# Head-interleaved column order for the q/k projection weights, rotary products in that order, and a threefold DRAM staging of the turned q/k parts placed with two wide DMAs each

A Trainium2 kernel in raw Bass, reviewed for correctness before it was run.

## The reference

~~~python
import numpy as np
import jax
import jax.numpy as jnp
def _softmax(x, axis=-1):
    return jax.nn.softmax(x, axis=axis)
def _gelu(x):
    return jax.nn.gelu(x, approximate=True)
def _silu(x):
    return jax.nn.silu(x)
def _sigmoid(x):
    return jax.nn.sigmoid(x)
def _layernorm(x, axis=-1, eps=1e-05):
    m = jnp.mean(x, axis=axis, keepdims=True)
    v = jnp.var(x, axis=axis, keepdims=True)
    return (x - m) / jnp.sqrt(v + eps)
def _scatter_add(tgt, idx, src, axis=0):
    return tgt.at[idx].add(src)
def _segment_sum(src, seg, n):
    return jax.ops.segment_sum(src, seg, n)
kernel_name = 'mk_sandwich_d1_jaxref_r4_190b6e'
def setup_inputs(seed: int=0):
    np.random.seed(seed)
    _w = jnp.asarray
    def _L0_attn_setup():
        import jax, jax.numpy as jnp
        import numpy as np
        H = 16
        def rotate_half(x):
            x1 = x[..., ::2]
            x2 = x[..., 1::2]
            return jnp.concatenate((-x2, x1), axis=-1)
        def rope_cache(n, hd):
            freqs = 10000.0 ** (-jnp.arange(0, hd, 2, dtype=jnp.float32) / hd)
            angles = jnp.arange(n, dtype=jnp.float32)[:, None] * freqs
            sin = jnp.sin(angles)
            cos = jnp.cos(angles)
            sin = jnp.stack([sin, sin], axis=-1).reshape(n, hd)
            cos = jnp.stack([cos, cos], axis=-1).reshape(n, hd)
            return (sin, cos)
        key = jax.random.key(seed)
        k1, k2, k3 = jax.random.split(key, 3)
        dim, inner = (256, 256)
        x = jax.random.normal(k1, (2, 512, dim), dtype=jnp.float32)
        w_qkv = jax.random.normal(k2, (dim, 3 * inner), dtype=jnp.float32) * dim ** (-0.5)
        w_out = jax.random.normal(k3, (inner, dim), dtype=jnp.float32) * inner ** (-0.5)
        b_out = jnp.zeros((dim,), dtype=jnp.float32)
        return {'x': x, 'w_qkv': w_qkv, 'w_out': w_out, 'b_out': b_out}
    _L0_attn_in = _L0_attn_setup()
    def _L0_ffn_setup():
        import jax, jax.numpy as jnp
        import numpy as np
        TOP_K = 2
        key = jax.random.key(seed)
        ks = jax.random.split(key, 7)
        B, L, D, H, E, S = (2, 512, 256, 128, 16, 512)
        s = lambda fan_in: (1.0 / np.sqrt(fan_in)).astype(np.float32)
        return {'x': jax.random.normal(ks[0], (B, L, D), jnp.float32), 'gate_w': jax.random.normal(ks[1], (E, D), jnp.float32) * s(D), 'w1': jax.random.normal(ks[2], (E, H, D), jnp.float32) * s(D), 'w2': jax.random.normal(ks[3], (E, D, H), jnp.float32) * s(H), 'sfc1': jax.random.normal(ks[4], (S, D), jnp.float32) * s(D), 'sfc2': jax.random.normal(ks[5], (S, D), jnp.float32) * s(D), 'sfc3': jax.random.normal(ks[6], (D, S), jnp.float32) * s(S)}
    _L0_ffn_in = _L0_ffn_setup()
    _d = {'L0_attn_x': _L0_attn_in['x'], 'L0_attn_w_qkv': _L0_attn_in['w_qkv'], 'L0_attn_w_out': _L0_attn_in['w_out'], 'L0_attn_b_out': _L0_attn_in['b_out'], 'L0_ffn_gate_w': _L0_ffn_in['gate_w'], 'L0_ffn_w1': _L0_ffn_in['w1'], 'L0_ffn_w2': _L0_ffn_in['w2'], 'L0_ffn_sfc1': _L0_ffn_in['sfc1'], 'L0_ffn_sfc2': _L0_ffn_in['sfc2'], 'L0_ffn_sfc3': _L0_ffn_in['sfc3']}
    _x0 = _d['L0_attn_x']
    _d['L0_attn_x'] = jax.random.normal(jax.random.fold_in(jax.random.key(seed), 1), (8, 512, 256), dtype=_x0.dtype)
    del _x0
    return _d
def reference(L0_attn_x, L0_attn_w_qkv, L0_attn_w_out, L0_attn_b_out, L0_ffn_gate_w, L0_ffn_w1, L0_ffn_w2, L0_ffn_sfc1, L0_ffn_sfc2, L0_ffn_sfc3):
    def _L0_attn_ref(x, w_qkv, w_out, b_out):
        import jax, jax.numpy as jnp
        import numpy as np
        H = 16
        def rotate_half(x):
            x1 = x[..., ::2]
            x2 = x[..., 1::2]
            return jnp.concatenate((-x2, x1), axis=-1)
        def rope_cache(n, hd):
            freqs = 10000.0 ** (-jnp.arange(0, hd, 2, dtype=jnp.float32) / hd)
            angles = jnp.arange(n, dtype=jnp.float32)[:, None] * freqs
            sin = jnp.sin(angles)
            cos = jnp.cos(angles)
            sin = jnp.stack([sin, sin], axis=-1).reshape(n, hd)
            cos = jnp.stack([cos, cos], axis=-1).reshape(n, hd)
            return (sin, cos)
        b, n, dim = x.shape
        qkv = x @ w_qkv
        q, k, v = jnp.split(qkv, 3, axis=-1)
        heads = lambda t: t.reshape(b, n, H, -1).transpose(0, 2, 1, 3)
        q, k, v = (heads(q), heads(k), heads(v))
        hd = q.shape[-1]
        sin, cos = rope_cache(n, hd)
        q = q * cos + rotate_half(q) * sin
        k = k * cos + rotate_half(k) * sin
        scale = hd ** (-0.5)
        dots = jnp.einsum('bhid,bhjd->bhij', q, k) * scale
        attn = jax.nn.softmax(dots, axis=-1)
        out = jnp.einsum('bhij,bhjd->bhid', attn, v)
        out = out.transpose(0, 2, 1, 3).reshape(b, n, H * hd)
        return out @ w_out + b_out
    def _L0_ffn_ref(x, gate_w, w1, w2, sfc1, sfc2, sfc3):
        import jax, jax.numpy as jnp
        import numpy as np
        TOP_K = 2
        B, L, D = x.shape
        E = gate_w.shape[0]
        shared = jnp.einsum('bls,ds->bld', jax.nn.silu(jnp.einsum('bld,sd->bls', x, sfc1)) * jnp.einsum('bld,sd->bls', x, sfc2), sfc3)
        logits = jnp.einsum('bld,ed->ble', x, gate_w)
        top_w, top_idx = jax.lax.top_k(logits, TOP_K)
        top_w = jax.nn.softmax(top_w, axis=-1)
        xf = x.reshape(-1, D)
        T = xf.shape[0]
        idx = top_idx.reshape(T, TOP_K)
        wk = top_w.reshape(T, TOP_K)
        dispatch = jnp.zeros((T, E), xf.dtype).at[jnp.arange(T)[:, None], idx].add(wk)
        h = jax.nn.silu(jnp.einsum('td,ehd->teh', xf, w1))
        moe = jnp.einsum('teh,te,edh->td', h, dispatch, w2)
        return moe.reshape(B, L, D) + shared
    x = L0_attn_x
    x = x + _layernorm(_L0_attn_ref(_layernorm(x, axis=-1), L0_attn_w_qkv, L0_attn_w_out, L0_attn_b_out), axis=-1)
    x = x + _layernorm(_L0_ffn_ref(_layernorm(x, axis=-1), L0_ffn_gate_w, L0_ffn_w1, L0_ffn_w2, L0_ffn_sfc1, L0_ffn_sfc2, L0_ffn_sfc3), axis=-1)
    return x
_drawn_inputs = setup_inputs
def setup_inputs(seed=0):
    import zlib
    import numpy as np
    out = dict(_drawn_inputs(seed))
    spreads = {'L0_attn_b_out': (0.0, 0.1)}
    factors = {}
    for name, (base, spread) in spreads.items():
        noise = np.random.default_rng([zlib.crc32(name.encode()), seed]).standard_normal(out[name].shape)
        drawn = base * np.exp(spread * noise) if base else spread * noise
        out[name] = jnp.asarray(drawn.astype(out[name].dtype))
    for name, factor in factors.items():
        out[name] = (out[name] * factor).astype(out[name].dtype)
    return out
~~~

## The kernel before

This version passed the check below.

Parts that the change does not touch are left out, as marked.

~~~python
import math
import concourse.bass as bass
from concourse import mybir
from contextlib import ExitStack
B, N, D, H, HD = 8, 512, 256, 16, 16
P = 128
QT = N // P
DC = D // P
GH = 4
ROW = D + 2
PADS = 2 * B * N
NT = B * QT
E, HID = 16, 128
S = 512
SC = S // P
TILES = 2 * NT + E
REGION = NT * P + P
RECORDS = E * REGION + E * P
W1, W2 = 0, E * DC * HID
S1 = W2 + E * D
S2, S3 = S1 + DC * S, S1 + 2 * DC * S
ALL = S3 + SC * D
CHUNKS = ALL // N + 2
NG = H // GH
NGT = B * NG
EPS = 1e-5
# ... lines 27 to 30 left out
ALU = mybir.AluOpType
ACT = mybir.ActivationFunctionType
AX = mybir.AxisListType
def attention(nc, ctx, x_in, w_qkv, cos_in, sin_in, ident_in, turns, rows_in, split, later_weights, X, O_rows, ident, pad,
              banks, held_parts, qk, v_first, halves, norm_parts, ahead):
    def sb(name, shape, dt=F32):
        return ctx.enter_context(nc.sbuf_tensor(name, shape, dt))
    def sem(name):
        return ctx.enter_context(nc.semaphore(name))
# ... lines 40 to 47 left out
    O = O_rows[:, :, 0:D]
    qk_raw = [sb(f"qk_raw{i}", [P, 2 * D]) for i in range(2)]
    scratch = sb("scratch", [P, QT * D])
    xn = scratch[:, :].rearrange("p (t d) -> p t d", d=D)
    rope_a, rope_b = scratch[:, 0:2 * D], scratch[:, 2 * D:4 * D]
    v_aug = [v_first, sb("v_aug1", [P, QT, H, 2 * HD])]
    turned_hi = [sb(f"turned_hi{k}", [P, N], F32R) for k in "qk"]
    turned_lo = [sb(f"turned_lo{k}", [P, N], F32R) for k in "qk"]
    q_st = [sb(f"q_st{i}", [P, 4, N], F32R) for i in range(3)]
    k_st = [sb(f"k_st{i}", [P, 4, N], F32R) for i in range(3)]
    probs_all = sb("probs", [P, 4, 2, N])
    probs = [[probs_all[:, 2 * k + p, :, :] for p in range(2)] for k in range(2)]
    w_raw = probs_all[:, 0:2, :, :].rearrange("p a b n -> p (a b n)")[:, 0:DC * 3 * D].rearrange("p (c n) -> p c n", c=DC)
    turned = turns[0:4 * N, :].rearrange("(j k c p a) d -> j k c p (a d)", j=2, k=2, c=2, a=2)
    negmax = [sb(f"negmax{i}", [P, QT, GH]) for i in range(2)]
    parts = sb("parts", [P, GH, 2, QT])
    part_r = sb("part_r", [P, QT, GH], F32R)
    max_rows = sb("max_rows", [GH * 2 * QT, P], F32R)
    turned_av, o_blocks = sb("turned_av", [P, N]), sb("o_blocks", [P, N // 32, 32])
    rden = sb("rden", [P, N // 32])
    score, ring, av, misc = banks[0], banks[1:3], banks[3], banks[4]
    DOUBLE = NGT * 8 - 14
    def score_of(R):
        return ring[0] if R > DOUBLE and R % 2 else score
    held = sem("held")
    filled, x_first, x_second, x_third, x_rest, w_loaded, tables = (
# ... lines 74 to 90 left out
    FIRST_CHUNK = 2
    chunk_at = lambda G: G - FIRST_CHUNK if 0 <= G - FIRST_CHUNK < CHUNKS else None
    LEAD = 14
    ROUNDS = [(G, r) for G in range(-5, NGT) for r in range(8)]
    TAIL = [(NGT, r) for r in range(4)]
# ... lines 96 to 104 left out
    AHEAD_OF_ROUNDS = [
# ... lines 106 to 108 left out
    LAST_AHEAD = (-2, 3)
    FIRST_BY_VECTOR = (1, 2, 3)
    def copied(b, t):
        return b * QT + t + 1 - len(FIRST_BY_VECTOR) * min(b, 1)
    STEADY = {(0, 1): ("v", 4, 0), (0, 5): ("v", 4, 1), (0, 7): ("turn", 4, 0), (1, 1): ("turn", 3, 1), (1, 5): ("xt", 7, 0),
# ... lines 114 to 117 left out
            return ("m", G + 1, 0) if 0 <= G + 1 < NGT else None
        if (G % NG, r) not in STEADY:
            return None
        what, ahead, n = STEADY[G % NG, r]
        b = (G + ahead) // NG
        if not 1 <= b < B or b == 1 and what in ("xt", "qk"):
            return None
        return (what, 2 * b + n // 2, n % 2) if what == "turn" else (what, b, n)
    MISC = [(G, r, misc_at(G, r)) for G, r in ROUNDS if misc_at(G, r)]
    MISC_BEFORE = {now[2]: before[2] for before, now in zip(MISC, MISC[1:])}
    def number(Gn, p, t):
        return Gn * 8 + p * 4 + t
    def rope_products(engine, t, raw, a, b, done):
        heads = lambda x: x.rearrange("p (h d) -> p h d", d=HD)
        src = heads(raw)
        c = cos[:, t, :].unsqueeze(1).broadcast_to([P, 2 * H, HD])
        engine.tensor_tensor(heads(a), src, c, ALU.mult).then_inc(done, 1)
        for half in range(2):
            cols = slice(8 * half, 8 * half + 8)
            engine.tensor_tensor(heads(b)[:, :, cols], src[:, :, 1 - half::2],
                                 sin[:, t, cols].unsqueeze(1).broadcast_to([P, 2 * H, 8]), ALU.mult).then_inc(done, 1)
    def wait_placed(engine, J, kind):
        engine.wait_ge(placed[kind], 16 * 6 * (J + 1))
    def operands(G, p):
        return (st[G // 2 % 3][:, G % 2 * 2 + p, :] for st in (q_st, k_st))
    def norm_at(G):
        b = (G + 8) // NG
        return b if G % NG == 0 and 2 <= b < B else None
    def place(engine, J, kind):
        engine.wait_ge(stored[kind], 32 * (J + 1))
        if J >= 3:
            engine.wait_ge(sc_ps, (J - 3) * 32 + 32)
        st = (q_st, k_st)[kind][J % 3]
        for off, part in ((0, 0), (16, 1 - kind), (32, kind)):
            heads = turned[J % 2, kind, part].rearrange("(h a d) n -> a d h n", a=2, d=HD)
            for a in range(2):
                engine.dma_start(st[64 * a + off:64 * a + off + HD, :, :].bitcast(F32), heads[a]).then_inc(placed[kind], 16)
    def sync_engine(sp):
        sp.dma_start(X[:, 0:QT, :], x_v[:, 0:QT, :]).then_inc(x_first, 16)
        sp.dma_start(w_raw[:, :, :], w_v).then_inc(w_loaded, 16)
        sp.dma_start(ident[:, :], ident_in).then_inc(tables, 16)
        sp.dma_start(cos[:, :, :], cos_in.rearrange("(t p) d -> p t d", p=P)).then_inc(tables, 16)
        sp.dma_start(sin[:, :, :], sin_in.rearrange("(t p) d -> p t d", p=P)).then_inc(tables, 16)
        sp.dma_start(X[:, QT:2 * QT, :], x_v[:, QT:2 * QT, :]).then_inc(x_second, 16)
        experts_t, w_out, gate_t, b_out = later_weights
        split_v = split.rearrange("c p a k r -> c k p a r")
        def load_chunk(c):
            if c > 1:
                sp.wait_ge(chunk_out[c % 2], 32 * (c // 2))
            if c < CHUNKS - 2:
                sp.dma_start(chunk[c % 2], experts_t[:, c * N:(c + 1) * N]).then_inc(chunk_in[c % 2], 16)
            elif c == CHUNKS - 2:
                heads = w_out.rearrange("(a g d) f -> g a d f", a=2, d=HD)
                for g in range(GH):
                    sp.dma_start(chunk[c % 2][32 * g:32 * g + 32, :], heads[g]).then_inc(chunk_in[c % 2], 16)
            else:
                sp.dma_start(chunk[c % 2][:, 0:D], gate_t).then_inc(chunk_in[c % 2], 16)
                sp.dma_start(chunk[c % 2][:, D:2 * D], b_out[None, :].broadcast_to([P, D])).then_inc(chunk_in[c % 2], 16)
        def store_chunk(c):
            sp.wait_ge(chunk_low, c + 1)
            for k, src in enumerate((chunk_hi[c % 2].bitcast(F32), chunk[c % 2])):
                sp.dma_start(split_v[c, k], src.rearrange("p (a r) -> p a r", r=P)).then_inc(chunk_out[c % 2], 16)
        def store(J, kind):
            for part, (src, done) in enumerate(((turned_hi, high_done), (turned_lo, low_done))):
                sp.wait_ge(done, J * 2 + kind + 1)
                sp.dma_start(turned[J % 2, kind, part], src[kind][:, :].bitcast(F32)).then_inc(stored[kind], 16)
        def place_maxima(G):
            sp.wait_ge(mt_done, G + 1)
            for p in range(2):
                for a in range(2):
                    i = 2 * p + a
                    sp.dma_start(q_st[G // 2 % 3][64 * a + 48:64 * a + 50, G % 2 * 2 + p, :].bitcast(F32),
                                 max_rows[2 * QT * i:2 * QT * (i + 1), :].bitcast(F32)).then_inc(max_placed[G % 2], 16)
        sp.wait_ge(consts, 1)
        for i in range(3):
            for st, rows in ((q_st, zero_rows), (k_st, one_rows)):
                for a in range(2):
                    sp.dma_start(st[i][64 * a + 48:64 * a + 64, :, :].bitcast(F32),
                                 rows.unsqueeze(1).broadcast_to([HD, 4, N])).then_inc(rows_set, 16)
        sp.wait_ge(rows_set, 16 * 12)
        for b in range(2, 5):
            sp.dma_start(X[:, b * QT:(b + 1) * QT, :], x_v[:, b * QT:(b + 1) * QT, :]).then_inc(x_third, 16)
        for kind in range(2):
            store(0, kind)
        place(sp, 0, 0)
        for kind in range(2):
            store(1, kind)
        place(sp, 1, 0)
        wait_placed(sp, 0, 1)
        place(sp, 1, 1)
        for G in range(-1, NGT):
            turn, b = G % NG, (G + NG) // NG
            if turn == 1 and 1 <= b < B:
                store(2 * b, 1)
                place(sp, 2 * b, 0)
            if turn == 2 and 1 <= b < B:
                store(2 * b + 1, 0)
            if 0 <= G + 1 < NGT:
                place_maxima(G + 1)
            if G == -1:
                for b in range(5, B):
                    sp.dma_start(X[:, b * QT:(b + 1) * QT, :], x_v[:, b * QT:(b + 1) * QT, :]).then_inc(x_rest, 16)
            if turn == 1 and 1 <= b < B:
                place(sp, 2 * b, 1)
            if chunk_at(G - 1) is not None:
                store_chunk(chunk_at(G - 1))
            if chunk_at(G) is not None:
                load_chunk(chunk_at(G))
            if turn == 2 and 1 <= b < B:
                store(2 * b + 1, 1)
                place(sp, 2 * b + 1, 0)
                place(sp, 2 * b + 1, 1)
            if turn == 0 and 1 <= b < B:
                store(2 * b, 0)
            if G == NGT - 4:
                for i in range(2):
                    sp.wait_ge(chunk_out[i], 32 * (CHUNKS // 2))
                sp.wait_ge(v_ps, 2 * B)
                sp.wait_ge(turn_ps, 4 * B)
                sp.wait_ge(av_ps, (B - 1) * NG * QT)
                ahead["sync"](sp)
            if G == 0:
                sp.dma_start(rows_in[E * REGION:, :].rearrange("(s p) d -> p s d", p=P), pad[:, :].unsqueeze(1).broadcast_to([P, E, ROW])).then_inc(filled, 16)
        sp.wait_ge(filled, 16)
    def gpsimd_engine(pool):
        ahead["constants"]()
        nc.gpsimd.memset(pad[:, 0:D + 1], 0.0)
# ... lines 245 to 270 left out
        def max_split(Gn):
# ... lines 272 to 277 left out
            pool.wait_ge(nm_hi, Gn + 1)
            nc.gpsimd.tensor_copy(part(0), part_r[:, :, :].bitcast(F32)).then_inc(nm_done, 1)
            nc.gpsimd.tensor_tensor(part(1), maxima, part_r[:, :, :].bitcast(F32), ALU.subtract).then_inc(nm_done, 1)
        def chunk_rest(c):
            pool.wait_ge(chunk_high, c + 1)
            nc.gpsimd.tensor_tensor(chunk[c % 2], chunk[c % 2], chunk_hi[c % 2].bitcast(F32), ALU.subtract).then_inc(chunk_low, 1)
        pool.wait_ge(tables, 48)
        row_scale(0)
# ... lines 286 to 314 left out
    def scalar_engine(act):
        def a_job(b, what, n, bank=misc):
            if what == "xt":
                act.wait_ge(xt_ps, b * DC + n + 1)
                if b > 0 and n == 0:
                    act.wait_ge(v_ps, b * 2)
                nc.scalar.copy(xt_hi[:, n, :], bank[:, :]).then_inc(xth_done, 1)
            if what == "qk":
                act.wait_ge(qk_ps, b * QT + n + 1)
                if b * QT + n > 1:
                    act.wait_ge(qk_done, b * QT + n - 1)
                nc.scalar.copy(qk_raw[n % 2][:, :], bank[:, :]).then_inc(qk_out, 1)
            if what == "v":
                act.wait_ge(v_ps, b * 2 + n + 1)
                if b > 1 and n == 0:
                    act.wait_ge(av_ps, (b - 1) * NG * QT)
                nc.scalar.copy(v_aug[b % 2][:, 2 * n:2 * n + 2, :, 0:HD].rearrange("p t h d -> p (t h) d"),
                               bank[:, :].rearrange("p (h d) -> p h d", d=HD)).then_inc(v_done, 1)
        def turned_high(J, kind, bank=misc):
            act.wait_ge(turn_ps, J * 2 + kind + 1)
            if J > 0:
                act.wait_ge(stored[kind], 32 * J)
            nc.scalar.copy(turned_hi[kind][:, :], bank[:, :]).then_inc(high_done, 1)
        def misc_job(what, Gm, p):
            if what == "turn":
                turned_high(Gm, p)
            elif what == "m":
                act.wait_ge(mt_ps, Gm + 1)
                if Gm > 0:
                    act.wait_ge(max_placed[(Gm - 1) % 2], 64 * ((Gm - 1) // 2 + 1))
                nc.scalar.copy(max_rows[:, :], misc[0:GH * 2 * QT, 0:P]).then_inc(mt_done, 1)
            else:
                a_job(Gm, what, p)
        def operand_done():
            act.wait_ge(v_ps, 2 * B)
            act.wait_ge(o_done, 2 * DC)
        act.wait_ge(w_loaded, 16)
        nc.scalar.copy(w_hi[:, :, :], w_raw[:, :, :]).then_inc(w_hi_done, 1)
        act.wait_ge(ones_v, 1)
        for what, b, n, place_of in AHEAD_OF_ROUNDS[:-1]:
            if what == "turn":
                if (b, n) == (1, 0):
                    place(act, 0, 1)
                turned_high(b, n, places[place_of])
            elif what != "qk" or b > 0 or n not in FIRST_BY_VECTOR:
                a_job(b, what, n, places[place_of])
        for G, r in ROUNDS:
            if G >= 0:
                R = G * 8 + r
                before = G * QT + r // 2 - 1
                if before > 0:
                    act.wait_ge(av_ps, before)
                for a in range(2):
                    act.wait_ge(sc_ps, R * 2 + a + 1)
                    nc.scalar.activation(probs[r // 2 % 2][r % 2][:, a, :], score_of(R)[:, a, :], ACT.Exp,
                                         scale=HD ** -0.5).then_inc(exp_done, 1)
            if misc_at(G, r):
                misc_job(*misc_at(G, r))
# ... lines 373 to 375 left out
            if r == 2 and chunk_at(G - 1) is not None:
                c = chunk_at(G - 1)
                act.wait_ge(chunk_in[c % 2], 16 * (c // 2 + 1 + (0, 3, 1)[max(c - CHUNKS + 3, 0)]))
                nc.scalar.copy(chunk_hi[c % 2], chunk[c % 2]).then_inc(chunk_high, 1)
            ahead["scalar"](act, G, r, operand_done)
    def vector_engine(dve):
# ... lines 382 to 391 left out
        def norm_apply(b, t):
# ... lines 393 to 398 left out
            nc.vector.tensor_scalar(xn[:, t, :], X[:, b * QT + t, :], meanvar[:, t, 0:1], rstd[:, t:t + 1],
                                    ALU.subtract, ALU.mult).then_inc(xn_done, 1)
        def xt_low(b, c, bank=misc):
            dve.wait_ge(xth_done, b * DC + c + 1)
            nc.vector.tensor_tensor(xt_lo[:, c, :], bank[:, :], xt_hi[:, c, :].bitcast(F32),
                                    ALU.subtract).then_inc(xtl_done, 1)
        def turned_low(J, kind, bank=misc):
            dve.wait_ge(high_done, J * 2 + kind + 1)
            nc.vector.tensor_tensor(turned_lo[kind][:, :], bank[:, :], turned_hi[kind][:, :].bitcast(F32),
                                    ALU.subtract).then_inc(low_done, 1)
        def row_max(Gn, p, t):
            dve.wait_ge(nat_ps, number(Gn, p, t) + 1)
# ... lines 411 to 414 left out
        def turn_values(Gn):
# ... lines 416 to 419 left out
            dve.wait_ge(av_read, Gn + 1)
            nc.vector.reciprocal(rden[:, :], turned_av[:, HD::2 * HD]).then_inc(rden_done, 1)
        def normalise(Gn):
            half = Gn % 2
# ... lines 424 to 426 left out
            nc.vector.tensor_tensor(
                o_blocks[:, :, half * HD:(half + 1) * HD],
                turned_av[:, :].rearrange("p (q j) -> p q j", j=2 * HD)[:, :, 0:HD],
                rden[:, :].unsqueeze(2).broadcast_to([P, N // 32, HD]), ALU.mult).then_inc(on_done, 1)
        def turn_back(Gn):
            b, c = Gn // NG, Gn % NG // 2
            dve.wait_ge(on_done, Gn + 1)
            if Gn == NGT - NG + 1:
                dve.wait_ge(chunk_out[1], 32 * (CHUNKS // 2))
            nc.vector.transpose(turned_rows(O, b, c), o_blocks[:, :, :].rearrange("p (a q) j -> p a (q j)", a=2)).then_inc(o_done, 1)
        dve.wait_ge(x_first, 16)
        for t in range(QT):
            norm_stats(0, t)
        norm_aggregate(0)
        dve.wait_ge(w_hi_done, 1)
        nc.vector.tensor_tensor(w_lo[:, :, :], w_raw[:, :, :], w_hi[:, :, :].bitcast(F32),
                                ALU.subtract).then_inc(w_split, 1)
        for t in range(QT):
            norm_apply(0, t)
        for c in range(DC):
            xt_low(0, c, places[c])
        dve.wait_ge(x_second, 16)
        for t in range(QT):
            norm_stats(1, t)
        norm_aggregate(1)
        dve.wait_ge(tables, 48)
        for i, t in enumerate(FIRST_BY_VECTOR):
            dve.wait_ge(qk_ps, t + 1)
            if i > 1:
# ... lines 456 to 496 left out
    def tensor_engine(pe):
# ... lines 498 to 565 left out
        def scores(G, p, kt, a):
            R = G * 8 + kt * 2 + p
# ... lines 568 to 583 left out
            if kt == 0:
                pe.wait_ge(v_done, b * 2 + 1)
                if G == 0:
                    pe.wait_ge(qk_out, copied(1, 3))
                if G > 0:
                    pe.wait_ge(av_read, G)
            if kt == QT // 2:
                pe.wait_ge(v_done, b * 2 + 2)
            for i in range(GH):
                last = nc.tensor.matmul(av[32 * i:32 * i + 32, :], v_aug[b % 2][:, kt, g * GH + i, :],
                                        probs[kt % 2][i // 2][:, i % 2, :], start=kt == 0, stop=kt == QT - 1)
            last.then_inc(av_ps, 1)
        pe.wait_ge(w_hi_done, 1)
        pe.wait_ge(tables, 48)
        pe.wait_ge(xn_done, QT)
        def job_ahead(what, b, n, place_of):
            if what == "qk" and b == 0 and n == 0:
                pe.wait_ge(w_split, 1)
            if what == "xt" and b == 1:
                pe.wait_ge(v_done, n + 1)
            if what == "turn":
                turn_job(b, n, places[place_of])
            else:
                a_job(b, what, n, places[place_of])
        for job in AHEAD_OF_ROUNDS[:-1]:
            job_ahead(*job)
        for G, r in ROUNDS:
            if 0 <= G < NGT:
                scores(G, r % 2, r // 2, 0)
            if natural_at(G, r):
# ... lines 614 to 620 left out
            if (G, r) == LAST_AHEAD:
                job_ahead(*AHEAD_OF_ROUNDS[-1])
            ahead["tensor"](pe, G, r, lambda: pe.wait_ge(max_done, NGT * 8))
        attend(NGT - 1, QT - 1)
    return sync_engine, gpsimd_engine, scalar_engine, vector_engine, tensor_engine
# ... lines 626 to 647 left out
def feed_forward(nc, ctx, iota_in, upper_in, split, rows_in, rows_out, out, X, O_rows, ident, pad, before):
    def sb(name, shape, dt=F32):
        return ctx.enter_context(nc.sbuf_tensor(name, shape, dt))
    def sem(name):
        return ctx.enter_context(nc.semaphore(name))
    def live(b):
        return 0 <= b < B
    O = O_rows[:, :, 0:D]
# ... lines 656 to 663 left out
    with ExitStack() as for_attention:
        qk = [for_attention.enter_context(nc.sbuf_tensor(f"qk{i}", [P, QT, 2 * D], F32)) for i in range(2)]
        v_first = for_attention.enter_context(nc.sbuf_tensor("v_aug0", [P, QT, H, 2 * HD], F32))
    shared = sb("shared", [P, (ALL - S1) // P, 2, P], F32R)
    wide_bank = lambda name: ctx.enter_context(nc.psum_tensor(name, [P, 2, N], F32))
    banks = [wide_bank("scores"), wide_bank("ring0"), wide_bank("ring1")]
    banks += [ctx.enter_context(nc.psum_tensor(x, [P, N], F32)) for x in ("av", "misc")]
# ... lines 671 to 676 left out
    split_v = split.rearrange("c p a k r -> p c a k r")
    def part(T, c0, n):
        return [T[:, c0 // P:(c0 + n) // P, k, :].rearrange("p a r -> p (a r)") if n == P else
                T[:, c0 // P:(c0 + n) // P, k, :] for k in range(2)]
# ... lines 681 to 686 left out
    ROWS = [0, 2, 4, 6, 7, 1, 3, 5]
    EARLY = 5
# ... lines 689 to 696 left out
    WO, GW, BIAS = 0, DC * D, DC * D + DC * P
    LAST = B + 1
# ... lines 699 to 703 left out
    RING = {job: n for n, job in enumerate(ring_jobs())}
    RING_AT = ring_jobs()
# ... lines 706 to 711 left out
    def early(m):
        return 0 <= m < EARLY * SC
    def operand_free(engine, b):
        if b == B - 1:
            engine.wait_ge(proj_s, 2 * B)
        else:
            if b > 1:
                engine.wait_ge(gate_s, b - 1)
            if b % 2 == 0 and b > 0:
                engine.wait_ge(g_s, b // 2 * SC)
    def ring_free(pe, job):
        n = RING[job]
# ... lines 724 to 780 left out
    def rows_high(act, b):
        if not live(b):
            return
        if b > 0:
            act.wait_ge(proj_s, 2 * b)
        nc.scalar.copy(projected_rows(0), operand_rows(b)).then_inc(oh_s, 1)
    def rows_low(dve, b):
        if not live(b):
            return
        dve.wait_ge(oh_s, b + 1)
        nc.vector.tensor_tensor(projected_rows(1), operand_rows(b), projected_rows(0).bitcast(F32), ALU.subtract).then_inc(ol_s, 1)
    def high(act, b):
        for c in range(DC):
            act.wait_ge(xt_s, b * DC + c + 1)
            if c == 0:
                operand_free(act, b)
            nc.scalar.copy(operand(b)[0][:, c, :], ring_of(("xt", b, c))[:, :]).then_inc(xh_s, 1)
    def second_norm(act, s):
        act.wait_ge(nmr_s, 2 * s + 2)
# ... lines 800 to 802 left out
    def low(dve, b):
        hi, lo = operand(b)
        for c in range(DC):
            dve.wait_ge(xh_s, b * DC + c + 1)
            nc.vector.tensor_tensor(lo[:, c, :], ring_of(("xt", b, c))[:, :], hi[:, c, :].bitcast(F32), ALU.subtract).then_inc(xl_s, 1)
    def statistics(dve, s, i, source, to):
        n = 2 * s + i
# ... lines 810 to 823 left out
    def residual_rows(dve, s):
        dve.wait_ge(pow_s, s + 1)
        for t in range(QT):
            nc.vector.scalar_tensor_tensor(X[:, s * QT + t, :], bank_y[t // 2][:, t % 2 * D:(t % 2 + 1) * D], rstd[:, t:t + 1],
                                           X[:, s * QT + t, :], ALU.mult, ALU.add).then_inc(z1_s, 1)
        nc.vector.tensor_tensor(shift[:, s * QT:(s + 1) * QT], meanvar[0][:, :, 0], rstd[:, :], ALU.mult).then_inc(nmr_s, 1)
    def second_statistics(dve, s):
        dve.wait_ge(z1_s, (s + 1) * QT)
# ... lines 832 to 834 left out
    def scale_of_mean(dve, s):
# ... lines 836 to 838 left out
        nc.vector.scalar_tensor_tensor(nmr[:, :], meanvar[1][:, :, 0], -1.0, result[:, 0, :],
                                       ALU.mult, ALU.mult).then_inc(nmr_s, 1)
    def ahead_sync(sp):
        sp.dma_start(small.rearrange("p (c a) k r -> p c a k r", a=SC).bitcast(F32), split_v[:, CHUNKS - 2:CHUNKS]).then_inc(small_in, 16)
# ... lines 843 to 854 left out
    def ahead_scalar(act, G, r, operand_done):
        if (G, r) == (NGT - 3, 5):
            operand_done()
            nc.scalar.copy(ident_r[:, :], ident[:, :]).then_inc(masks, 1)
            rows_high(act, 0)
        if (G, r) == (NGT - 1, 1):
# ... lines 861 to 883 left out
    with ExitStack() as sub:
        sbt = lambda name, shape, dt=F32: sub.enter_context(nc.sbuf_tensor("a_" + name, shape, dt))
# ... lines 886 to 967 left out
        def scalar(act):
# ... lines 969 to 973 left out
            def hidden(m):
                act.wait_ge(h_s, m + 1)
                if m > 1:
                    act.wait_ge(y_s, m - 1)
                nc.scalar.copy(h_hi[m % 2][:, :], silu[m % 2][:, :]).then_inc(hh_s, 1)
            def keep(i):
                b = ROWS[i]
                act.wait_ge(y_s, i * SC + SC)
                for h in range(2):
                    act.wait_ge(first_rows[h], 32 * (b + 1))
                    act.wait_ge(copied[h], 32 * (b + 1))
                    at = b * QT + 2 * h
                    nc.scalar.copy(O[:, at:at + 2, :], bank_s[h][:, :].rearrange("p (t d) -> p t d", d=D)).then_inc(kept_s, 1)
            def logits_out(b):
                act.wait_ge(gate_s, b + 1)
                if b > 0:
                    act.wait_ge(lg_s, b)
                nc.scalar.copy(lt[:, :], ring_of(("gate", b, 0))[0:E, :]).then_inc(lt_s, 1)
            second_norm(act, 0)
            act.wait_ge(consts_in, 32)
            nc.scalar.copy(upper_r[:, :], upper[:, :]).then_inc(masks, 1)
            nc.scalar.activation(ones_r[:, :], upper[:, :], ACT.Copy, scale=0.0, bias=1.0).then_inc(masks, 1)
            for s in range(1, LAST + 1):
# ... lines 997 to 1018 left out
        def vector(dve):
            def multiply(m):
                dve.wait_ge(silu_s, m + 1)
                dve.wait_ge(g_s, m + 1)
                nc.vector.tensor_tensor(silu[m % 2][:, :], silu[m % 2][:, :], bank_g[:, :], ALU.mult).then_inc(h_s, 1)
            def hidden_low(m):
                dve.wait_ge(hh_s, m + 1)
                nc.vector.tensor_tensor(h_lo[m % 2][:, :], silu[m % 2][:, :], h_hi[m % 2][:, :].bitcast(F32), ALU.subtract).then_inc(hl_s, 1)
            def best_two(b):
                bank_l = ring_of(("l", b, 0))
# ... lines 1029 to 1034 left out
                dve.wait_ge(ratio_s, b + 1)
                nc.vector.tensor_tensor(power[:, 1, :], top[:, :, 1], top[:, :, 0], ALU.subtract).then_inc(gap_s, 1)
                for t in range(QT):
                    last = nc.vector.max_index(topi[:, t, :], top[:, t, :], bank_l[:, t * E:(t + 1) * E])
# ... lines 1039 to 1059 left out
            def two_weights(b):
# ... lines 1061 to 1065 left out
                dve.wait_ge(inverse_s, b + 1)
                nc.vector.tensor_tensor(second, result[:, 1, :], first, ALU.mult).then_inc(wts_s, 1)
            def slot_rows(b):
                if not live(b):
# ... lines 1070 to 1072 left out
                nc.vector.tensor_tensor(chosen[:, :, :].rearrange("p (t k) e -> p t k e", k=2),
                                        hot[b % 2][:, :, :].rearrange("p (t k) e -> p t k e", k=2),
                                        rank.unsqueeze(2).broadcast_to([P, QT, 2, E]), ALU.mult).then_inc(table_s, 1)
                dve.wait_ge(table_s, 2 * b + 1)
                nc.vector.tensor_reduce(slots[:, :], chosen[:, :, :], AX.X, ALU.add).then_inc(table_s, 1)
                dve.wait_ge(table_s, 2 * b + 2)
                nc.vector.scalar_tensor_tensor(tiles(slots_i, b).rearrange("p t k -> p (t k)"), ids[:, :, :].rearrange("p t k -> p (t k)"), float(REGION),
                                               slots[:, :], ALU.mult, ALU.add).then_inc(slot_s, 1)
            chain = [0]
            def after(instruction):
# ... lines 1083 to 1085 left out
            def counts():
                dve.wait_ge(total_s, 1)
                after(nc.vector.tensor_copy(total[:, :], ring_of(("total", 0, 0))[:, 0:E]))
                nc.vector.scalar_tensor_tensor(counts_i[:, :], iota[0:1, :], float(REGION), total[0:1, :], ALU.mult, ALU.add).then_inc(counts_s, 1)
            def ends():
                after(nc.vector.tensor_tensor(wide[:, :, :], total[:, :].unsqueeze(2).broadcast_to([P, E, NT]),
# ... lines 1092 to 1098 left out
            def owners():
# ... lines 1100 to 1103 left out
                after(nc.vector.tensor_reduce(passed_sum[:, :], passed[:, :, :], AX.X, ALU.add))
                nc.vector.tensor_scalar(owner[:, 0:1], passed_sum[:, 0:1], float(E - 1), float(D // P), ALU.min, ALU.mult).then_inc(table_s, 1)
                nc.vector.scalar_tensor_tensor(owner[:, 1:2], step, float(P), passed_sum[:, 1:2], ALU.mult, ALU.add).then_inc(table_s, 1)
            def tables():
                dve.wait_ge(turned_s, 1)
# ... lines 1109 to 1151 left out
        def tensor(pe):
            def gate(b):
# ... lines 1154 to 1157 left out
                ring_free(pe, ("gate", b, 0))
                products(nc, ring_of(("gate", b, 0))[:, :], [(part(small, GW + c * P, P), (hi[:, c, :], lo[:, c, :])) for c in range(DC)]).then_inc(gate_s, 1)
            def logits(b):
                if not live(b):
# ... lines 1162 to 1181 left out
            def first(m):
# ... lines 1183 to 1188 left out
                if m > 0:
                    pe.wait_ge(silu_s, m)
                products(nc, bank_a[:, :], [(weight(S1 + c * S + n * P, P), turned[c]) for c in range(DC)]).then_inc(a_s, 1)
                if m > 0:
                    pe.wait_ge(h_s, m)
                products(nc, bank_g[:, :], [(weight(S2 + c * S + n * P, P), turned[c]) for c in range(DC)]).then_inc(g_s, 1)
            def second(m):
                if not early(m):
# ... lines 1197 to 1234 left out
    with ExitStack() as sub:
        sbt = lambda name, shape, dt=F32: sub.enter_context(nc.sbuf_tensor("m_" + name, shape, dt))
        msem = lambda name: sub.enter_context(nc.semaphore("m_" + name))
        PAIRS = TILES // 2
        LOADS, HELD = 9, 4
# ... lines 1240 to 1264 left out
        X_AHEAD, SILU_LAG, TURN_LAG, OUT_LAG = 1, 1, 2, 3
        STEPS = range(-X_AHEAD, PAIRS + OUT_LAG + 1)
        M0, M1 = EARLY * SC, B * SC
        NORM_AT = {M0 + q: j for j, q in enumerate((3, 4, 5, 6, 7, 8, 9))}
        ADDED, PLAIN, AHEAD = B - 2, 2, 6
# ... lines 1270 to 1272 left out
        def sends(i):
            return 32 * len(range(i, PAIRS, LOADS))
        def all_sent(engine):
            for i in range(LOADS):
                engine.wait_ge(sent[i], sends(i))
        def sync(sp):
            AT = 16
# ... lines 1280 to 1331 left out
        def scalar(act):
            def high(i):
                for c in range(DC):
                    act.wait_ge(tr_s, (i - EARLY) * DC + c + 1)
                    act.wait_ge(g_s, i * SC)
                    nc.scalar.copy(t_hi[:, c, :], bank_t[c][:, :]).then_inc(hi_s, 1)
            def silus(m):
                act.wait_ge(a_s, m + 1)
                act.wait_ge(hl_s, m - 1)
                nc.scalar.activation(silu[m % 2][:, :], bank_a[m % 2][:, :], ACT.Silu).then_inc(silu_s, 1)
            def hidden(m):
                act.wait_ge(h_s, m + 1)
                act.wait_ge(y_s, m - 1)
                act.wait_ge(mh_s, PAIRS)
                nc.scalar.copy(h_hi[m % 2][:, :], silu[m % 2][:, :]).then_inc(hh_s, 1)
            def keep(i):
                act.wait_ge(y_s, i * SC + SC)
                for h in range(2):
                    at = ROWS[i] * QT + 2 * h
                    nc.scalar.copy(O[:, at:at + 2, :], bank_y[h][:, :].rearrange("p (t d) -> p t d", d=D)).then_inc(kept_s, 1)
            def normalise(j):
                act.wait_ge(nmr_s, 2 * B + j + 1)
# ... lines 1354 to 1356 left out
            for s in STEPS:
                x, i, t, o = s + X_AHEAD, s - SILU_LAG, s - TURN_LAG, s - OUT_LAG - 1
                if of(x):
                    act.wait_ge(xt_s, x + 1)
                    if x > 1:
                        act.wait_ge(mh_s, x - 1)
                    nc.scalar.copy(x_hi[x % 2], bank_x[x % 2]).then_inc(xhi_s, 1)
                if of(t):
                    act.wait_ge(gt_s, t + 1)
                    if t > 1:
                        act.wait_ge(my_s, t - 1)
                    nc.scalar.copy(g_hi[t % 2][:, :, :], bank_gt[t % 2]).then_inc(ghi_s, 1)
                if of(i):
                    act.wait_ge(pre_s, i + 1)
# ... lines 1371 to 1394 left out
        def vector(dve):
            def low(i):
                for c in range(DC):
                    dve.wait_ge(hi_s, (i - EARLY) * DC + c + 1)
                    nc.vector.tensor_tensor(t_lo[:, c, :], bank_t[c][:, :], t_hi[:, c, :].bitcast(F32), ALU.subtract).then_inc(lo_s, 1)
            def multiply(m):
                dve.wait_ge(silu_s, m + 1)
                dve.wait_ge(g_s, m + 1)
                nc.vector.tensor_tensor(silu[m % 2][:, :], silu[m % 2][:, :], bank_g[m % 2][:, :], ALU.mult).then_inc(h_s, 1)
            def hidden_low(m):
                dve.wait_ge(hh_s, m + 1)
                nc.vector.tensor_tensor(h_lo[m % 2][:, :], silu[m % 2][:, :], h_hi[m % 2][:, :].bitcast(F32), ALU.subtract).then_inc(hl_s, 1)
            def whole(j):
                if j < PLAIN:
# ... lines 1409 to 1436 left out
            def scale_of_mean(j):
# ... lines 1438 to 1440 left out
                nc.vector.scalar_tensor_tensor(nmr[j % 2][:, :], meanvar[j % 2][:, :, 0], -1.0, rstd[j % 2][:, :],
                                               ALU.mult, ALU.mult).then_inc(shifted, 1)
                dve.wait_ge(shifted, j + 1)
                nc.vector.tensor_tensor(nmr[j % 2][:, :], nmr[j % 2][:, :], shift[:, ROWS[j] * QT:(ROWS[j] + 1) * QT], ALU.subtract).then_inc(nmr_s, 1)
# ... lines 1445 to 1483 left out
        def tensor(pe):
            AT = 16
# ... lines 1486 to 1572 left out
def transformer_layer(nc, x, w_qkv, w_out, b_out, gate_t, experts_t, cos, sin, ident_in, iota,
                      upper, steps, rows128, rows_in, rows_out, out):
    with ExitStack() as ctx:
        X = ctx.enter_context(nc.sbuf_tensor("X", [P, NT, D], F32))
        O_rows = ctx.enter_context(nc.sbuf_tensor("O", [P, NT, ROW], F32))
        pad = ctx.enter_context(nc.sbuf_tensor("pad", [P, ROW], F32))
        ident = ctx.enter_context(nc.sbuf_tensor("identity", [P, P], F32))
        records = nc.dram_tensor("records", (RECORDS, ROW), F32, kind="Internal").ap()
        split = nc.dram_tensor("split", (CHUNKS, P, SC, 2, P), F32, kind="Internal").ap()
# ... lines 1582 to 1589 left out
def kernel(L0_attn_x, L0_attn_w_qkv, L0_attn_w_out, L0_attn_b_out, L0_ffn_gate_w, L0_ffn_w1, L0_ffn_w2,
# ... lines 1591 to 1605 left out
    inputs = {
# ... lines 1607 to 1620 left out
        "rows128": np.tile(np.arange(NT, dtype=np.float32) * P, (P, 1)),
        "iota": np.tile(np.arange(E, dtype=np.float32), (P, 1)),
    }
    nc = bacc.Bacc("TRN2", target_bir_lowering=False, num_devices=1)
    aps = {k: nc.dram_tensor("in_" + k, a.shape, mybir.dt.from_np(a.dtype), kind="ExternalInput").ap()
           for k, a in inputs.items()}
    out = nc.dram_tensor("out", (B, N, D), F32, kind="ExternalOutput").ap()
    rows_in, rows_out = (nc.dram_tensor(name, (TILES * P, D), F32, kind="Internal").ap() for name in ("rows_in", "rows_out"))
# ... lines 1629 to 1632 left out
~~~

## The change

The change permutes the q and k columns of `w_hi` and `w_lo` while they are split, so that each turned block of 128 rows comes out ordered by half, head dimension and head. The high and low parts are then staged in DRAM already repeated in the hi/lo order that `q_st` and `k_st` need. `place` can move 48 partitions with one contiguous DMA per half, where it needed three strided ones. The rotary products follow the new order, and `place(sp, 2 * b, 0)` moves one group earlier, directly behind its store.

~~~diff
--- before.py
+++ after.py
@@ -57,9 +57,9 @@
     k_st = [sb(f"k_st{i}", [P, 4, N], F32R) for i in range(3)]
     probs_all = sb("probs", [P, 4, 2, N])
     probs = [[probs_all[:, 2 * k + p, :, :] for p in range(2)] for k in range(2)]
     w_raw = probs_all[:, 0:2, :, :].rearrange("p a b n -> p (a b n)")[:, 0:DC * 3 * D].rearrange("p (c n) -> p c n", c=DC)
-    turned = turns[0:4 * N, :].rearrange("(j k c p a) d -> j k c p (a d)", j=2, k=2, c=2, a=2)
+    turned = turns[0:6 * N, :].rearrange("(j k a c x s) d -> j k a c x (s d)", j=2, k=2, a=2, c=3, s=2)
     negmax = [sb(f"negmax{i}", [P, QT, GH]) for i in range(2)]
     parts = sb("parts", [P, GH, 2, QT])
     part_r = sb("part_r", [P, QT, GH], F32R)
     max_rows = sb("max_rows", [GH * 2 * QT, P], F32R)
@@ -126,33 +126,37 @@
     MISC = [(G, r, misc_at(G, r)) for G, r in ROUNDS if misc_at(G, r)]
     MISC_BEFORE = {now[2]: before[2] for before, now in zip(MISC, MISC[1:])}
     def number(Gn, p, t):
         return Gn * 8 + p * 4 + t
+    placed_columns = lambda T, c: T[:, c, 0:2 * D].rearrange("p (k x h) -> p k x h", x=2 * HD, h=GH)
+    weight_pieces = [((lambda T, c=c: placed_columns(T, c)), w_raw[:, c, 0:2 * D].rearrange("p (k h x) -> p k x h", h=GH, x=2 * HD),
+                      placed_columns(w_hi, c).bitcast(F32)) for c in range(DC)]
+    weight_pieces.append((lambda T: T[:, :, 2 * D:3 * D], w_raw[:, :, 2 * D:3 * D], w_hi[:, :, 2 * D:3 * D].bitcast(F32)))
     def rope_products(engine, t, raw, a, b, done):
-        heads = lambda x: x.rearrange("p (h d) -> p h d", d=HD)
+        heads = lambda x: x.rearrange("p (k d h) -> p k d h", d=HD, h=GH)
         src = heads(raw)
-        c = cos[:, t, :].unsqueeze(1).broadcast_to([P, 2 * H, HD])
-        engine.tensor_tensor(heads(a), src, c, ALU.mult).then_inc(done, 1)
+        table = lambda x: x.unsqueeze(1).unsqueeze(3).broadcast_to([P, 2 * H // GH, x.shape[1], GH])
+        engine.tensor_tensor(heads(a), src, table(cos[:, t, :]), ALU.mult).then_inc(done, 1)
         for half in range(2):
             cols = slice(8 * half, 8 * half + 8)
-            engine.tensor_tensor(heads(b)[:, :, cols], src[:, :, 1 - half::2],
-                                 sin[:, t, cols].unsqueeze(1).broadcast_to([P, 2 * H, 8]), ALU.mult).then_inc(done, 1)
+            engine.tensor_tensor(heads(b)[:, :, cols], src[:, :, 1 - half::2], table(sin[:, t, cols]), ALU.mult).then_inc(done, 1)
     def wait_placed(engine, J, kind):
-        engine.wait_ge(placed[kind], 16 * 6 * (J + 1))
+        engine.wait_ge(placed[kind], 16 * 2 * (J + 1))
     def operands(G, p):
         return (st[G // 2 % 3][:, G % 2 * 2 + p, :] for st in (q_st, k_st))
     def norm_at(G):
         b = (G + 8) // NG
         return b if G % NG == 0 and 2 <= b < B else None
     def place(engine, J, kind):
-        engine.wait_ge(stored[kind], 32 * (J + 1))
+        engine.wait_ge(stored[kind], 48 * (J + 1))
+        if J > 0:
+            wait_placed(engine, J - 1, kind)
         if J >= 3:
             engine.wait_ge(sc_ps, (J - 3) * 32 + 32)
         st = (q_st, k_st)[kind][J % 3]
-        for off, part in ((0, 0), (16, 1 - kind), (32, kind)):
-            heads = turned[J % 2, kind, part].rearrange("(h a d) n -> a d h n", a=2, d=HD)
-            for a in range(2):
-                engine.dma_start(st[64 * a + off:64 * a + off + HD, :, :].bitcast(F32), heads[a]).then_inc(placed[kind], 16)
+        for a in range(2):
+            engine.dma_start(st[64 * a:64 * a + 48, :, :].bitcast(F32),
+                             turned[J % 2, kind, a].rearrange("c (d h) n -> (c d) (h n)", h=4)).then_inc(placed[kind], 16)
     def sync_engine(sp):
         sp.dma_start(X[:, 0:QT, :], x_v[:, 0:QT, :]).then_inc(x_first, 16)
         sp.dma_start(w_raw[:, :, :], w_v).then_inc(w_loaded, 16)
         sp.dma_start(ident[:, :], ident_in).then_inc(tables, 16)
@@ -179,9 +183,10 @@
                 sp.dma_start(split_v[c, k], src.rearrange("p (a r) -> p a r", r=P)).then_inc(chunk_out[c % 2], 16)
         def store(J, kind):
             for part, (src, done) in enumerate(((turned_hi, high_done), (turned_lo, low_done))):
                 sp.wait_ge(done, J * 2 + kind + 1)
-                sp.dma_start(turned[J % 2, kind, part], src[kind][:, :].bitcast(F32)).then_inc(stored[kind], 16)
+                for c in [c for c in range(3) if (0, 1 - kind, kind)[c] == part]:
+                    sp.dma_start(turned[J % 2, kind, :, c], src[kind][:, :].bitcast(F32)).then_inc(stored[kind], 16)
         def place_maxima(G):
             sp.wait_ge(mt_done, G + 1)
             for p in range(2):
                 for a in range(2):
@@ -201,16 +206,14 @@
             store(0, kind)
         place(sp, 0, 0)
         for kind in range(2):
             store(1, kind)
-        place(sp, 1, 0)
-        wait_placed(sp, 0, 1)
-        place(sp, 1, 1)
+        for kind in range(2):
+            place(sp, 1, kind)
         for G in range(-1, NGT):
             turn, b = G % NG, (G + NG) // NG
             if turn == 1 and 1 <= b < B:
                 store(2 * b, 1)
-                place(sp, 2 * b, 0)
             if turn == 2 and 1 <= b < B:
                 store(2 * b + 1, 0)
             if 0 <= G + 1 < NGT:
                 place_maxima(G + 1)
@@ -228,8 +231,9 @@
                 place(sp, 2 * b + 1, 0)
                 place(sp, 2 * b + 1, 1)
             if turn == 0 and 1 <= b < B:
                 store(2 * b, 0)
+                place(sp, 2 * b, 0)
             if G == NGT - 4:
                 for i in range(2):
                     sp.wait_ge(chunk_out[i], 32 * (CHUNKS // 2))
                 sp.wait_ge(v_ps, 2 * B)
@@ -332,9 +336,9 @@
                                bank[:, :].rearrange("p (h d) -> p h d", d=HD)).then_inc(v_done, 1)
         def turned_high(J, kind, bank=misc):
             act.wait_ge(turn_ps, J * 2 + kind + 1)
             if J > 0:
-                act.wait_ge(stored[kind], 32 * J)
+                act.wait_ge(stored[kind], 48 * J)
             nc.scalar.copy(turned_hi[kind][:, :], bank[:, :]).then_inc(high_done, 1)
         def misc_job(what, Gm, p):
             if what == "turn":
                 turned_high(Gm, p)
@@ -348,9 +352,10 @@
         def operand_done():
             act.wait_ge(v_ps, 2 * B)
             act.wait_ge(o_done, 2 * DC)
         act.wait_ge(w_loaded, 16)
-        nc.scalar.copy(w_hi[:, :, :], w_raw[:, :, :]).then_inc(w_hi_done, 1)
+        for out, raw, _ in weight_pieces:
+            nc.scalar.copy(out(w_hi), raw).then_inc(w_hi_done, 1)
         act.wait_ge(ones_v, 1)
         for what, b, n, place_of in AHEAD_OF_ROUNDS[:-1]:
             if what == "turn":
                 if (b, n) == (1, 0):
@@ -437,11 +442,11 @@
         dve.wait_ge(x_first, 16)
         for t in range(QT):
             norm_stats(0, t)
         norm_aggregate(0)
-        dve.wait_ge(w_hi_done, 1)
-        nc.vector.tensor_tensor(w_lo[:, :, :], w_raw[:, :, :], w_hi[:, :, :].bitcast(F32),
-                                ALU.subtract).then_inc(w_split, 1)
+        dve.wait_ge(w_hi_done, DC + 1)
+        for out, raw, high in weight_pieces:
+            nc.vector.tensor_tensor(out(w_lo), raw, high, ALU.subtract).then_inc(w_split, 1)
         for t in range(QT):
             norm_apply(0, t)
         for c in range(DC):
             xt_low(0, c, places[c])
@@ -592,14 +597,14 @@
             for i in range(GH):
                 last = nc.tensor.matmul(av[32 * i:32 * i + 32, :], v_aug[b % 2][:, kt, g * GH + i, :],
                                         probs[kt % 2][i // 2][:, i % 2, :], start=kt == 0, stop=kt == QT - 1)
             last.then_inc(av_ps, 1)
-        pe.wait_ge(w_hi_done, 1)
+        pe.wait_ge(w_hi_done, DC + 1)
         pe.wait_ge(tables, 48)
         pe.wait_ge(xn_done, QT)
         def job_ahead(what, b, n, place_of):
             if what == "qk" and b == 0 and n == 0:
-                pe.wait_ge(w_split, 1)
+                pe.wait_ge(w_split, DC + 1)
             if what == "xt" and b == 1:
                 pe.wait_ge(v_done, n + 1)
             if what == "turn":
                 turn_job(b, n, places[place_of])
~~~

## The check

The check is the build for the chip, then a run in the instruction-level simulator with its race detector on. The run must end, and the outputs must be finite and agree with the reference within bounds. The ways it can end:

A. it passes
B. a data race: two accesses to the same memory (SBUF, PSUM or DRAM) that nothing orders, a PSUM bank conflict among them
C. a semaphore race: a wait that different increments can meet, or an increment or clear that is not ordered with a wait and can change what the wait sees
D. deadlock or hang: instructions wait on each other for ever, whether the build finds the cycle, the simulator stops, or the run times out
E. NaN or inf turns up in an output or on the way
F. wrong values: finite, but they differ from the reference by more than the check allows
G. a read of memory that was never written or still holds another tile's data, or an access out of bounds
H. the build refuses the kernel: no space, an operand or instruction that the hardware rules do not allow, or a check of the builder such as low-precision accumulation
I. the chip stops the program with an error

## The review, before the run

**Column permutation.** `w_raw` is read as `(k h x)` with h=4 and x=32, and `placed_columns` writes `(k x h)`, with k=4 blocks of 128.
- Source column `128k + 32h + 16a + d` goes to `128k + 64a + 4d + h`. The head within the block is 2h+a.
- The old `"(h a d) n -> a d h n"` gave the same head to partition half a and slot h, so `operands` still selects head 4g+2p+a.
- Block k is kind*2 + J%2, and the v columns are copied unpermuted.

**Rotary products.** `"p (k d h)"` gives [128, 8, 16, 4], and `2 * H // GH` is 8.
- The table becomes [P,1,16,1], broadcast to that shape. `src[:, :, 1 - half::2]` still strides d.
- The patterns have three free dimensions. `slot_rows` already gives a `tensor_tensor` on VectorE such an operand (`rank.unsqueeze(2).broadcast_to([P, QT, 2, E])`). The GpSimd use is the less certain one.
- Each call still makes three increments of `done`.

**DRAM layout.** 6N = 3072 rows, divided by 2·2·2·3·2 = 48, gives x=64 and rows of 512.
- If `turns` is one of the `rows_*` tensors, 10240 rows suffice. The flattened `out` would have 4096.
- `turned[J % 2, kind, :, c]` is [2,64,512], in the partition order of the source [128,512].
- In `place`, the c step is 64·512 = 32768 = 16·2048, so `(c d)` merges into 48 rows.
- Copies c=0,1,2 hold parts 0, 1-kind, kind. These match the old offsets 0, 16, 32.
- DMA shapes that differ in form have precedents: `max_rows` [8,128] into [2,512], and `heads[g]` [2,16,f] into 32 partitions of `chunk`.

**`stored`.** For kind 0, part 0 feeds c=0,2 and part 1 feeds c=1. For kind 1, the split is 0,1 and 2.
- Three DMAs make 48 per J, and both waits use 48.
- `turned_high(J)` waits for `48 * J` before overwriting `turned_hi`. `turned_low` follows it through `high_done`.
- Stores of J+1 cannot start before all 48 of J have landed, so increments of different J do not mix.

**`placed`.** Two DMAs make 32 per J, and `wait_placed` uses `16 * 2 * (J + 1)`.
- `place` now waits for J-1, so only J's increments can lift the count to 32(J+1).
- For kind 1, J=0 comes from the Scalar queue and J=1 from Sync behind that wait. This replaces the explicit `wait_placed(sp, 0, 1)`.

**DRAM reuse.** `store(2b, kind)` follows `place(2b-1, kind)` on Sync, which waited for placement 2b-2.
- `store(2b+1, kind)` follows `place(2b, kind)`, which waited for 2b-1.
- Both overwrites of `turned[J % 2]` are therefore ordered after the reads.

**The moved `place(2b, 0)`.** It runs at G=4(b-1), after `store(2b, 0)`.
- Its slot was last used by J=2b-3, whose scores end at G=4b-5. The wait `(J - 3) * 32 + 32` = 64(b-1) equals 16 increments for each of 4b-4 groups.
- The store already needed the turn at round 7 of G=4(b-1), so TensorE is past those scores and no cycle closes.
- For b=1, J=2 uses a fresh slot. Rows 48 to 63, which hold the constants and maxima, stay disjoint.

**Startup.** Sync stores both kinds of J=0 before `place(sp, 0, 0)`. ScalarE's `place(act, 0, 1)` needs only `stored[1]` at 48, so nothing waits in a circle.

**Weight split.** ScalarE and VectorE each make DC+1 = 3 increments.
- VectorE waits for `w_hi_done` at 3. TensorE waits for 3 there and for `w_split` at 3 before the first qk job.
- `w_raw` lies in `probs_all`. The first exponential writes it only after scores that depend on that wait.

**Numerics.** The split and the three products are the same; only the order of columns changes.

The least trusted places are the four-dimensional rotary operands on GpSimd, and any unseen wait that still counts 32 on `stored`. None shows in the code given.

A 88%, B 3%, C 2%, D 2%, E 0.5%, F 2%, G 0.5%, H 2%, I 0%.

Forecast: A

## The result

The version passed the check.

## An earlier try

An earlier version of this change failed with a semaphore race:

~~~text
SemaphoreRace: SP (I-99) increments semaphore 211:placedq from 32 to 48 and is not ordered after PE (I-4116)'s wait for it >= 32, which can be met by SP (I-86) (incremented it to 16), SP (I-87) (incremented it to 32) and also by SP (I-87) (incremented it to 32) and this update: on hardware the wait may pass after either.
~~~

From that version to this one:

~~~diff
--- before.py
+++ after.py
@@ -142,18 +142,20 @@
     def wait_placed(engine, J, kind):
         engine.wait_ge(placed[kind], 16 * 2 * (J + 1))
     def operands(G, p):
         return (st[G // 2 % 3][:, G % 2 * 2 + p, :] for st in (q_st, k_st))
     def norm_at(G):
         b = (G + 8) // NG
         return b if G % NG == 0 and 2 <= b < B else None
     def place(engine, J, kind):
         engine.wait_ge(stored[kind], 48 * (J + 1))
+        if J > 0:
+            wait_placed(engine, J - 1, kind)
         if J >= 3:
             engine.wait_ge(sc_ps, (J - 3) * 32 + 32)
         st = (q_st, k_st)[kind][J % 3]
         for a in range(2):
             engine.dma_start(st[64 * a:64 * a + 48, :, :].bitcast(F32),
                              turned[J % 2, kind, a].rearrange("c (d h) n -> (c d) (h n)", h=4)).then_inc(placed[kind], 16)
     def sync_engine(sp):
         sp.dma_start(X[:, 0:QT, :], x_v[:, 0:QT, :]).then_inc(x_first, 16)
         sp.dma_start(w_raw[:, :, :], w_v).then_inc(w_loaded, 16)
@@ -199,21 +201,20 @@
                                  rows.unsqueeze(1).broadcast_to([HD, 4, N])).then_inc(rows_set, 16)
         sp.wait_ge(rows_set, 16 * 12)
         for b in range(2, 5):
             sp.dma_start(X[:, b * QT:(b + 1) * QT, :], x_v[:, b * QT:(b + 1) * QT, :]).then_inc(x_third, 16)
         for kind in range(2):
             store(0, kind)
         place(sp, 0, 0)
         for kind in range(2):
             store(1, kind)
-        place(sp, 1, 0)
-        wait_placed(sp, 0, 1)
-        place(sp, 1, 1)
+        for kind in range(2):
+            place(sp, 1, kind)
         for G in range(-1, NGT):
             turn, b = G % NG, (G + NG) // NG
             if turn == 1 and 1 <= b < B:
                 store(2 * b, 1)
             if turn == 2 and 1 <= b < B:
                 store(2 * b + 1, 0)
             if 0 <= G + 1 < NGT:
                 place_maxima(G + 1)
             if G == -1:
~~~

## Which parts matter

Each of these was run through the same check:

- the change without its part at lines 147 to 154 (from `engine.wait_ge(stored[kind], 32 * (J + 1))`) of the kernel before: was refused by the build ("ValueError: Input dims and shape must have the same length. input_dims = [["h", "a", "d"], ["n"]], input_shape = [3, 64, 512] /   line 1591, in before: run_block(nc, sync, gpsimd, scalar, vector, tensor) /   line 633, in run_block: block.sync(sync)")
- the change without its part at lines 441 to 601 (from `dve.wait_ge(w_hi_done, 1)`) of the kernel before: failed with a data race ("RaceCondition: Single-core race (core 0) / READ(projected) without proper synchronization with prior op WRITE(projected) which is Activation instruction #2, but this READ is only synchronized with Activation instructions through #1. / Prior Instruction I-1176 : ACT TensorCopy out=[dt.float32r@projected_set+768:[[3072, 128], [1, 512]]] in=[dt.float32@probs_set+768:[[4096, 128], [128, 4], [1, 32], [32, 4]]]  update:S[w_hi_done]++1")

## Why

The pass rests on the counts and orders below. The earlier try and the two runs with a part left out settle three of them.

**`placed`, the riskiest place.** One `place` is now two DMAs of 16, so TensorE waits for 32 for J=0.
- The earlier try had the same two DMAs and the same `16 * 2 * (J + 1)`, but no wait for the placement of J-1 inside `place`. It failed as a semaphore race. SP's update of `placedq` "from 32 to 48" was not ordered after TensorE's wait for 32, and could itself help to meet that wait.
- 32 to 48 is the first of J=1's two increments, since J=0 accounts for 16 and 32.
- The shown version has `if J > 0:` with `wait_placed(engine, J - 1, kind)`. Sync issues J's DMAs only after J-1's full 32(J) have arrived, so the count reaches each threshold without help from the next J.
- For kind 1 the same line replaces `wait_placed(sp, 0, 1)`. J=0 is issued by ScalarE and J=1 by Sync.
- The kernel before had no such wait for q in the code shown, and it passed. Why it did is not settled.

**`w_hi_done` and `w_split`.** The split is DC + 1 = 3 instructions on each engine, so each semaphore ends at 3.
- The run that kept the old code at VectorE's and TensorE's waits failed with a data race. A read of `projected` was ordered only after ScalarE instruction #1, while #2 had written it.
- That part held `w_hi_done` and `w_split` waits and VectorE's subtraction. The report does not name the reading engine.
- The race names an output at `projected_set+768`, which is c=1, because 3D = 768. The output is 512 contiguous elements. The input steps are 128, 1 and 32, which is `(k x h)` written from `(k h x)`. This confirms the permutation the rest of the change relies on.

**Layout of `turned`.** The run with the old `place` was refused by the build: a view of shape [3, 64, 512] does not fit `"(h a d) n -> a d h n"`. It shows that the layout and `place` must change together. It says nothing about the new wait, which is shown by the earlier try instead.

**`stored`.** Part 0 and part 1 together feed c = 0, 1, 2, so three DMAs give 48 per J. `48 * (J + 1)` in `place` and `48 * J` in `turned_high` match. With 32 left in `turned_high`, ScalarE could overwrite `turned_hi` while a store still reads it. That slip was not run.

**Reuse of DRAM and operand slots.** `turned[J % 2]` is overwritten by `store(2b, kind)`, which follows `place(2b-1, kind)` on Sync. That call waited for placement 2b-2.
- From b=2 on, the moved `place(sp, 2 * b, 0)` waits for `sc_ps` at (2b-3)·32 + 32 = 64(b-1); for b=1, J=2 fills a fresh slot without that wait. That is 16 increments in each of 4b-4 groups, all the groups before the one whose turn it needs.
- Rows 48 to 63 of each half stay outside the 48 partitions written there.

**Values.** The columns are permuted alike in `w_hi` and `w_lo`. The rotary tables are broadcast over the new trailing h. `(c d)` recovers parts 0, 1-kind, kind at offsets 0, 16, 32. The passing comparison covers these together. No run isolates the rotary part.

## On a chip

No chip run is shown. The Trainium skill's page "DMA: Bandwidth & Descriptors" says two DMAs in flight on one semaphore can fill a wait's count early, which the J-1 wait prevents between successive J. Whether the wider DMAs save time, and whether the four-dimensional rotary operands run well on GpSimd, rests on nothing shown.

## The review in hindsight

The forecast was right. The deciding step was "`place` now waits for J-1, so only J's increments can lift the count to 32(J+1)". The earlier try shows that without that wait the check reports exactly this semaphore race, at J=1's first increment.

The count of three `w_hi_done` increments against waits of 3 was the other step that mattered. The run with the old waits raced on the second ScalarE copy.

No run isolates the two places the review trusted least. The review named the rotary operands on GpSimd and a hidden wait of 32 on `stored` as the places to trust least. The failing neighbours lay in `placed`, in `w_hi_done` and in the view of `turned` that `place` takes. It gave the general reason for the new wait and its part as a replacement for `wait_placed(sp, 0, 1)`, but did not say that kind 0 had no such line in the shown code of the kernel before.

## What to carry to other kernels

When several DMAs in turn raise one semaphore, check that the issuer waits for the previous batch's full count before it issues the next. Unless that or some other order puts them after the increments that a consumer's wait counts, or after the wait itself, the next batch's increments can help to meet it.

When one instruction is split into several, check every wait on its semaphore against the new total. A wait left at 1 covered only the first piece here, as the run with the old waits showed.
